# A change to a kernel

A Trainium2 kernel in raw Bass. Each change is traced through the code before it is run; then its result is given, and at the end why.

## The inputs

From the reference program:

~~~python
kernel_name = 'mk_macaron_d1_jaxref_r8_44e826'
~~~

The reference program's inputs, by name, type and shape:

~~~text
L0_attn_x: float32 [1, 2048, 128]
L0_attn_Wq: float32 [128, 128]
L0_attn_bq: float32 [128]
L0_attn_Wk: float32 [128, 128]
L0_attn_bk: float32 [128]
L0_attn_Wv: float32 [128, 128]
L0_attn_bv: float32 [128]
L0_attn_Wo: float32 [128, 128]
L0_attn_bo: float32 [128]
L0_ffn_ln1_w: float32 [128]
L0_ffn_ln2_w: float32 [128]
L0_ffn_wq: float32 [128, 128]
L0_ffn_wk: float32 [128, 64]
L0_ffn_wv: float32 [128, 64]
L0_ffn_wo: float32 [128, 128]
L0_ffn_router_w: float32 [128, 8]
L0_ffn_w_gate: float32 [8, 128, 448]
L0_ffn_w_up: float32 [8, 128, 448]
L0_ffn_w_down: float32 [8, 448, 128]
~~~

## The kernel

This version passes the check below. Parts that the changes do not touch are left out, as marked.

~~~python
import numpy as np
import concourse.bass as bass
from concourse import mybir
F32 = mybir.dt.float32
BF16 = mybir.dt.bfloat16
I32 = mybir.dt.int32
F16 = mybir.dt.float16
ALU = mybir.AluOpType
ACT = mybir.ActivationFunctionType
AX = mybir.AxisListType
T, D = 2048, 128
TT = T // 128
H, HD = 16, 8
HPG = 4
NG = H // HPG
CH = 512
NC = T // CH
TPC = CH // 128
# ... lines 19 to 25 stand in the diff
ONES = float(np.array([0x3F803F80], np.uint32).view(np.float32)[0])
LN_EPS, RMS_EPS = 1e-5, 1e-6
W_Q, W_QR, W_K, W_KR, W_V = range(5)
V_BO = 0
C_LN1, C_MUL, C_ADD, C_LN2 = 4, 5, 6, 7
TOPK = 2
NSLOT = (TOPK * T + E * 127) // 128
NK = TOPK * TT
SB, MB = 4, 3
BULK = 2 * NC
PB = 5
MD = 4
XR, OR = 8, 8
def core_schedule():
    chunks = [(0, 0), (0, 1), (1, 0), (1, 1), (0, 2), (0, 3), (1, 2), (1, 3)]
    for g in range(2, NG):
        chunks += [(g, c) for c in range(NC)]
    left = {g: max(j for j, ch in enumerate(chunks) if ch[0] == g) + 1 for g in range(NG)}
    todo = []
    for j, (g, c) in enumerate(chunks):
        units = []
        for qt in range(TPC):
            units += [(j, qt, h, 1, kc) for h in range(HPG) for kc in range(c)]
            some = min(HPG, TPC // (qt + 1))
            units += [(j, qt, h, some, c) for h in range(0, HPG, some)]
        todo += [("rowmax",) + u + (k == len(units) - 1,) for k, u in enumerate(units)]
    steps = [(j, kt) for j, (g, c) in enumerate(chunks) for kt in range(TPC * (c + 1))]
    events = []
    hop = 215.0
    pe = dve = act = 0.0
    banks = [0.0] * MB
    turn = done = 0
    split_due, late, ready = [], [], {}
    operands = [0.0, 0.0] + [float("inf")] * (NG - 2)
    def run_late(bank):
# ... lines 61 to 142 left out
            main(max(exp_at[HPG * s - 1] + hop + masking, sums_copied if pk == 0 else 0.0), 4 * n / 2.4 + 200,
                 min(j, len(chunks) - 1))
            values_at[s - 1] = pe
            events.append(("values", s - 1, pj, pk))
            if pj != j:
                events.append(("evacuate", pj))
                act = max(act, pe + hop) + 600
                sums_copied = act + hop
                late.append(("normalise", pj, act + hop))
    while late:
        run_late(turn % MB)
        turn += 1
    return chunks, events, pe
def macaron_kernel(nc, x_in, w5, b4, vecs, wo_w, rope, router, w_gate, w_up, w_down, out):
    def sb(name, shape, dt=F32):
        return nc.alloc_sbuf_tensor(name, shape, dt)
    xs = sb("xs", [128, TT, D])
    x1 = sb("x1", [128, TT, D])
    hT = sb("hT", [128, T])
    qa = sb("qa", [128, 2, HPG, T], BF16)
    ka = sb("ka", [128, 2, HPG, T], BF16)
    vv = sb("vv", [128, TT, H, HD + 1])
    probs = sb("probs", [128, 2, HPG, CH])
    rtab = probs[:, :, :, :].rearrange("p a h t -> p a (h t)")
    onat = sb("onat", [128, TT, D])
    arena = sb("arena", [128, 11 * CH])
    hn = onat
    def tmp(n):
        return arena[:, n * CH:(n + 1) * CH]
    otf = sb("otf", [128, 2, CH])
    rec = sb("rec", [128, 2, CH])
    w5s = otf[:, :, :].rearrange("p a t -> p (a t)")[:, 0:5 * D].rearrange("p (w d) -> p w d", w=5)
    b4s = sb("b4s", [128, 8])
    ln2s = sb("ln2s", [128, 1])
    vbc = sb("vbc", [128, 1, D])
# ... lines 178 to 184 stand in the diff
    moves = arena[:, mv0:mv0 + NK * NSLOT // 2].bitcast(F16).rearrange("p (k u) -> p k u", k=NK)
    xr0 = mv0 + NK * NSLOT // 2
    xring = arena[:, xr0:xr0 + XR * (D + TOPK)].rearrange("p (b c) -> p b c", b=XR)
    places = rtab[:, 0, :].bitcast(F16).rearrange("p (k c) -> p k c", k=NK)
    xt = hT[:, 0:2 * 128].rearrange("p (b t) -> p b t", b=2)
    obuf = hT[:, 256:256 + OR * D].rearrange("p (b d) -> p b d", b=OR)
    number = sb("number", [128, TOPK, TT])
    column = sb("column", [128, 128])
    choice = sb("choice", [128, NSLOT, TOPK])
    table = sb("table", [128, 1])
    slot_w = sb("slot_w", [128, XR + 1])
# ... lines 196 to 202 stand in the diff
    ones = sb("ones", [128, 1])
    every = sb("every", [128, 128], BF16)
    sooner = sb("sooner", [128, (TT + 1) * E], BF16)
    kstep = sb("kstep", [128, TT])
    jstep = sb("jstep", [128, NSLOT])
    before = sb("before", [128, E, E])
# ... lines 209 to 215 stand in the diff
    etf = sb("etf", [128, NSLOT])
    eti = sb("eti", [128, NSLOT], I32)
    identf = sb("identf", [128, 128])
    identb = sb("identb", [128, 128], BF16)
    mask_rows = sb("mask_rows", [128, 128], BF16)
    revi = sb("revi", [128, E], mybir.dt.int32)
    rev = sb("rev", [128, E])
    stats = sb("stats", [128, TT, 6])
    mv = sb("mv", [128, TT, 2])
    rst = sb("rst", [128, 4, TT])
    mpart = sb("mpart", [128, MD, HPG, TPC, NC])
    mx = sb("mx", [128, MD, 16])
    m3 = arena[0:16, CH:CH + MD * 3 * 64].bitcast(BF16).rearrange("p (j l t) -> p j l t", j=MD, l=3)
    mr = arena[0:16, 0:128]
    rden = sb("rden", [128, TPC, HPG, 1])
    gw = rec[:, :, :].rearrange("p a (b t e) -> p (a b) t e", t=TT, e=E)
    taken = rec[:, :, :].rearrange("p a t -> p (a t)")[:, 5 * TT * E:5 * TT * E + TT * E // 2].bitcast(BF16)
# ... lines 233 to 241 stand in the diff
    guard = nc.dram_tensor("guard", [MD, 3, 16, 128], BF16, kind="Internal").ap()
    tokens = nc.dram_tensor("tokens", [T, D + TOPK], F32, kind="Internal").ap()
    results = nc.dram_tensor("results", [TOPK * T, D], F32, kind="Internal").ap()
    weights_loaded = nc.alloc_semaphore("weights_loaded")
    router_loaded = nc.alloc_semaphore("router_loaded")
    weights_scaled = nc.alloc_semaphore("weights_scaled")
    sems = []
    def sem(name):
        s = nc.alloc_semaphore(name)
        sems.append(s)
        return s
    x_loaded = sem("x_loaded")
    const_ready = sem("const_ready")
    apart_set = sem("apart_set")
    apart_masked = sem("apart_masked")
    dve_s = sem("dve_s")
    pool_s = sem("pool_s")
    variance_ready = sem("variance_ready")
    table_loaded = [sem(f"table_loaded{c}") for c in range(NC)]
    x1_ready = sem("x1_ready")
    stats_ready = sem("stats_ready")
    roots_ready = sem("roots_ready")
    normed = sem("normed")
    tokens_turned = sem("tokens_turned")
    tokens_copied = sem("tokens_copied")
    projected = sem("projected")
    terms_ready = sem("terms_ready")
    rotated = sem("rotated")
    part0_ready = sem("part0_ready")
    remainder_ready = sem("remainder_ready")
    part1_ready = sem("part1_ready")
    part2_ready = sem("part2_ready")
    values_projected = sem("values_projected")
    values_ready = sem("values_ready")
    parts_stored = [sem(f"parts_stored{k}") for k in range(PB)]
# ... lines 277 to 298 left out
    dve_router_s = sem("dve_router_s")
# ... lines 300 to 327 left out
    expert_copied = sem("expert_copied")
    gate_up_ready = sem("gate_up_ready")
    silu_ready = sem("silu_ready")
    act_ready = sem("act_ready")
    down_copied = sem("down_copied")
    down_ready = sem("down_ready")
# ... lines 334 to 351 left out
    pbuf.append(rec[:, :, :].rearrange("p a t -> p (a t)")[:, 0:3 * CH // 2])
# ... lines 353 to 362 left out
    def load_operands(sp, g, cols, done):
        b, heads, rows = g % 2, slice(g * HPG, (g + 1) * HPG), 3 * HD
        for r in range(3):
            for src, at, dst in ((qsplit, 0, qa), (ksplit, r * HD, ka)):
                sp.dma_start(dst[r * rows:(r + 1) * rows, b, :, cols],
                             src.rearrange("l (i h) t -> (l i) h t", h=H)[at:at + rows, heads, cols]
# ... lines 369 to 373 left out
    with nc.Block() as block:
# ... lines 375 to 384 left out
        def _(pool):
# ... lines 386 to 390 left out
            pool.iota(revi[:, :], pattern=[[-1, E]], base=E, channel_multiplier=0).then_inc(pool_s, 1)
# ... lines 392 to 397 left out
            pool.iota(apart[:, 0, :], pattern=[[1, (TT + 1) * E]], base=-E, channel_multiplier=-1).then_inc(apart_set, 1)
# ... lines 399 to 406 left out
            pool.affine_select(out=before[:, :, :], in_=before[:, :, :], compare_op=ALU.is_ge, fill=1.0,
                               base=0, pattern=[[-1, E], [1, E]], channel_multiplier=0).then_inc(const_ready, 1)
# ... lines 409 to 420 left out
        def _(dve):
            dve.memset(vv[:, :, :, :], 1.0).then_inc(dve_s, 1)
            dve.wait_ge(apart_set, 1)
            dve.tensor_scalar(apart[:, 1, :], apart[:, 0, :], E - 1 - 2 ** 31, None, ALU.bitwise_and).then_inc(apart_masked, 1)
# ... lines 425 to 439 left out
                act.activation(key_guard(b), ones[64:96, 0:1].broadcast_to([32, HPG * T // 2]), ACT.Copy,
                               scale=ONES).then_inc(keys_guarded, 1)
            act.wait_ge(keys_guarded, 2)
    nc.all_engine_barrier(sems_to_clear=all_sems)
    for layer in range(NLAYER):
        with nc.Block() as block:
            @block.sync
            def _(sp):
                one = slice(layer, layer + 1)
                def load_table(c):
                    sp.dma_start(rtab[:, :, c * CH:(c + 1) * CH],
                                 rope[one].rearrange("o p a t -> (o p) a t")[:, :, c * CH:(c + 1) * CH]
                                 ).then_inc(table_loaded[c], 16)
                sp.wait_ge(variance_ready, 1)
                load_table(0)
                load_table(1)
                sp.dma_start(vbc[:, :, :].rearrange("p v d -> p (v d)"),
                             vecs[one].broadcast_to([128, D])).then_inc(vectors_loaded, 16)
                load_table(2)
                load_table(3)
                sp.dma_start(wos[:, :], wo_w[one].rearrange("o p d -> (o p) d")).then_inc(wo_loaded, 16)
                def load_first(c):
                    for i in (2 * c, 2 * c + 1):
                        sp.wait_ge(parts_stored[i % PB], stored(i))
                    load_operands(sp, 0, slice(c * CH, (c + 1) * CH), chunk_loaded[c])
                def load_second(c):
                    load_operands(sp, 1, slice(c * CH, (c + 1) * CH), second_loaded[c])
                for c in range(NC):
                    cols = slice(c * CH, (c + 1) * CH)
                    sp.wait_ge(part2_ready, 2 * c + 1)
                    sp.dma_start(qsplit[:, :, cols].rearrange("l p t -> p l t"), parts(2 * c)).then_inc(parts_stored[2 * c % PB], 16)
                    sp.wait_ge(part2_ready, 2 * c + 2)
                    sp.dma_start(ksplit[0:3, :, cols].rearrange("l p t -> p l t"),
                                 parts(2 * c + 1)).then_inc(parts_stored[(2 * c + 1) % PB], 16)
                    sp.dma_start(ksplit[3:5, :, cols].rearrange("l p t -> p l t"),
# ... lines 475 to 483 stand in the diff
                        g, c = chunks[j]
                        sp.wait_ge(guard_split, j + 1)
                        if j >= MD:
                            sp.wait_ge(guard_ready[j % MD], 16 * (j // MD))
                        sp.dma_start(guard[j % MD].rearrange("l r t -> r l t"), m3[:, j % MD, :, :]).then_inc(guard_stored[j % MD], 16)
                        sp.wait_ge(guard_stored[j % MD], 16 * (j // MD + 1))
                        sp.dma_start(qa[GUARD:GUARD + 3, g % 2, :, c * CH:(c + 1) * CH],
                                     guard[j % MD].rearrange("l (h q) t -> l h (q t)", h=HPG)).then_inc(guard_ready[j % MD], 16)
                        if j == 0:
                            sp.wait_ge(guard_zeroed, 1)
                            load_second(0)
                            load_second(1)
                        elif j == 2:
                            load_first(NC - 1)
# ... lines 498 to 508 stand in the diff
                sp.wait_ge(weights_scaled, 2)
                sp.dma_start(b4s[:, :], b4[one].rearrange("o p w -> (o p) w")).then_inc(next_loaded, 16)
                sp.wait_ge(output_normalised, len(chunks))
                sp.dma_start(w5s[:, :, :], w5[one].rearrange("o p w d -> (o p) w d")).then_inc(next_loaded, 16)
                sp.wait_ge(next_loaded, 32)
            @block.vector
            def _(dve):
                n = [0]
                def link(ins):
                    n[0] += 1
                    ins.then_inc(dve_s, 1)
                    dve.wait_ge(dve_s, n[0])
                dve.tensor_scalar(rst[:, 0, :], mv[:, :, 1], LN_EPS, None, ALU.add)
                dve.tensor_scalar(rst[:, 1, :], mv[:, :, 1], b4s[:, C_MUL:C_MUL + 1], b4s[:, C_ADD:C_ADD + 1],
                                  ALU.mult, ALU.add).then_inc(variance_ready, 1)
                dve.wait_ge(roots_ready, 1)
                link(dve.reciprocal(rst[:, 0:2, :], rst[:, 2:4, :]))
                def norms(c):
                    for t in range(TPC * c, TPC * (c + 1)):
                        dve.tensor_scalar(hn[:, t, :], xs[:, t, :], mv[:, t, 0:1], rst[:, 1, t:t + 1],
                                          ALU.subtract, ALU.mult).then_inc(normed, 1)
                for c in range(NC):
                    norms(c)
                def remainder(i):
                    rotation, rest = terms(i)
                    dve.wait_ge(part0_ready, i + 1)
                    dve.tensor_tensor(rest, rotation, parts(i)[:, 0, :], ALU.subtract).then_inc(remainder_ready, 1)
                for i in range(2 * NC):
                    c, which = i // 2, i % 2
                    if which == 0:
                        dve.wait_ge(table_loaded[c], 16)
                    if i >= 4:
                        dve.wait_ge(part2_ready, i - 3)
                    for k in (0, 1):
                        dve.wait_ge(projected, 2 * i + k + 1)
                        dve.scalar_tensor_tensor(terms(i)[k], ps[:, 2 + 2 * which + k, :],
                                                 b4s[:, 2 * which + k:2 * which + k + 1], rtab[:, k, c * CH:(c + 1) * CH],
                                                 ALU.add, ALU.mult).then_inc(terms_ready, 1)
# ... lines 547 to 554 left out
                def link(ins):
                    n[0] += 1
                    ins.then_inc(dve_core_s, 1)
                    dve.wait_ge(dve_core_s, n[0])
                for ev in events:
# ... lines 560 to 577 left out
                    elif kind == "maxout":
# ... lines 579 to 581 left out
                        src = ps[0:16, bank, 0:128]
                        link(dve.tensor_copy(m3[:, j % MD, 0, :], src))
                        dve.tensor_tensor(mr, src, m3[:, j % MD, 0, :], ALU.subtract).then_inc(filler_used, 1)
# ... lines 585 to 588 left out
                    elif kind == "normalise":
# ... lines 590 to 593 left out
                        dve.tensor_tensor(
                            onat[:, TPC * c:TPC * (c + 1), 32 * g:32 * g + 32].rearrange("p q (h i) -> p q h i", i=HD),
                            turned[:, :, :, 0:HD], rden[:, :, :, :].broadcast_to([128, TPC, HPG, HD]),
                            ALU.mult).then_inc(filler_used, 1)
# ... lines 598 to 603 left out
                    elif kind == "project":
                        c = ev[1]
                        rows = slice(TPC * c, TPC * (c + 1))
                        y = rec[:, 0, :].rearrange("p (t d) -> p t d", d=D)
# ... lines 608 to 613 left out
                        if layer == 1:
# ... lines 615 to 621 left out
                        if layer != 1:
                            dve.tensor_tensor(x1[:, rows, :], x1[:, rows, :], y, ALU.add).then_inc(residual_added, 1)
                            dve.wait_ge(residual_added, c + 1)
                            for k in range(TPC):
                                t = TPC * c + k
                                dve.tensor_tensor_reduce(rec[:, 1, k * D:(k + 1) * D], x1[:, t, :], x1[:, t, :],
                                                         1.0, 0.0, ALU.mult, ALU.add, rst[:, 2, t:t + 1]
# ... lines 629 to 631 left out
            def _(pool):
# ... lines 633 to 650 left out
                for ev in events:
                    if ev[0] == "scores":
                        _, s, j, kt, h = ev
                        if j == (NG - 1) * NC and kt == 0 and h == 0:
                            if layer == 0:
                                pool.wait_ge(router_loaded, 16)
                                pool.tensor_scalar(rts[:, :], rts[:, :], b4s[:, C_LN2:C_LN2 + 1], None,
                                                   ALU.mult).then_inc(weights_scaled, 1)
# ... lines 659 to 661 left out
                        if chunks[j] == (0, NC - 1) and kt == 0 and h == 0:
                            for t in range(TT):
                                pool.tensor_scalar(x1[:, t, :], xs[:, t, :], mv[:, t, 0:1], rst[:, 0, t:t + 1],
                                                   ALU.subtract, ALU.mult).then_inc(x1_ready, 1)
# ... lines 666 to 725 left out
            def _(pe):
                def turn_tokens(c):
                    for k in range(TPC):
# ... lines 729 to 732 left out
                        ins = pe.transpose(ps[:, c % 2, k * 128:(k + 1) * 128], hn[:, t, :], identf[:, :])
                    ins.then_inc(tokens_turned, 1)
                turn_tokens(0)
                for c in range(NC):
# ... lines 737 to 746 left out
                    for k in range(TPC):
                        t = TPC * c + k
                        ins = pe.matmul(ps[:, 6 + c % 2, k * 128:(k + 1) * 128], hT[:, t * 128:(t + 1) * 128],
                                        w5s[:, W_V, :], start=True, stop=True)
                    ins.then_inc(values_projected, 1)
# ... lines 752 to 755 left out
                def relay(c):
                    pe.wait_ge(residual_added, c + 1)
                    for k in range(TPC):
                        ins = pe.transpose(ps[:, c, k * 128:(k + 1) * 128], x1[:, TPC * c + k, :], identf[:, :])
                    ins.then_inc(rows_turned, 1)
                def logits(c):
                    pe.wait_ge(rows_copied, c + 1)
                    pe.wait_ge(weights_scaled, 1)
                    for t in range(TPC * c, TPC * (c + 1)):
                        pe.matmul(ps[:, 3, t * E:(t + 1) * E], hT[:, t * 128:(t + 1) * 128], rts[:, :], start=True, stop=True)
                last = max(k for k, ev in enumerate(events) if ev[0] == "values")
                for at, ev in enumerate(events):
# ... lines 768 to 781 left out
                    if kind == "rowmax":
# ... lines 783 to 790 left out
                        for k in range(some):
                            dst = ps[:, bank, k * n:(k + 1) * n]
                            ins = pe.matmul(dst, qa[0:KROWS, b, h0 + k, tile * 128:(tile + 1) * 128],
                                            ka[0:KROWS, b, h0 + k, kc * CH:kc * CH + n], start=True, stop=not diag)
                            if diag:
                                ins = pe.matmul(dst[:, n - 128:n], identb[:, :], mask_rows[:, :],
                                                start=False, stop=True)
                        ins.then_inc(filler_ready, 1)
# ... lines 799 to 802 left out
                    elif kind == "normalise":
                        j = ev[1]
                        pe.wait_ge(output_copied, j + 1)
                        for k in range(TPC):
                            ins = pe.transpose(ps[:, bank, k * 128:(k + 1) * 128],
                                               otf[:, j % 2, k * 128:(k + 1) * 128], identf[:, :])
                        ins.then_inc(filler_ready, 1)
                        written = mi
                    elif kind == "turn":
                        c = ev[1]
                        pe.wait_ge(filler_used, written)
                        for k in range(TPC):
                            ins = pe.transpose(ps[:, bank, k * 128:(k + 1) * 128], onat[:, TPC * c + k, :], identf[:, :])
                        ins.then_inc(filler_ready, 1)
                        written = mi
                    elif kind == "project":
                        c = ev[1]
                        pe.wait_ge(filler_used, written)
                        for k in range(TPC):
                            t = TPC * c + k
                            ins = pe.matmul(ps[:, bank, k * 128:(k + 1) * 128], hT[:, t * 128:(t + 1) * 128],
                                            wos[:, 0:D], start=True, stop=True)
                        ins.then_inc(filler_ready, 1)
# ... lines 826 to 832 left out
                    elif kind == "scores":
# ... lines 834 to 843 left out
                        dst = ps[:, u % SB, 0:n]
                        pe.matmul(dst, ka[0:KROWS, b, h, kt * 128:(kt + 1) * 128],
                                  qa[0:KROWS, b, h, c * CH + q0:(c + 1) * CH],
                                  start=True, stop=True).then_inc(scores_ready, 1)
                    elif kind == "values":
# ... lines 849 to 856 left out
                        for h in range(HPG):
                            ins = pe.matmul(ps[32 * h:32 * h + HD + 1, SB + MB, q0:CH],
                                            vv[:, kt, g * HPG + h, :], probs[:, s % 2, h, 0:CH - q0],
                                            start=kt == 0, stop=kt == TPC * (c + 1) - 1)
                        ins.then_inc(values_weighted, 1)
                logits(1)
                logits(2)
        with nc.Block() as block:
            @block.tensor
            def _(pe):
                if layer != 1:
                    pe.wait_ge(residual_added, NC)
                    for k in range(TPC):
                        t = TPC * (NC - 1) + k
                        ins = pe.transpose(ps[:, 4, k * 128:(k + 1) * 128], x1[:, t, :], identf[:, :])
                    ins.then_inc(h2_turned, 1)
                    pe.wait_ge(h2_copied, 1)
                    for k in range(TPC):
                        t = TPC * (NC - 1) + k
                        ins = pe.matmul(ps[:, 3, t * E:(t + 1) * E], hT[:, t * 128:(t + 1) * 128], rts[:, :],
                                        start=True, stop=True)
                    ins.then_inc(logits_ready, 1)
                    pe.wait_ge(taken_ready, 1)
                    pe.matmul(ps[:, 6, 0:128], taken, every[:, :], start=True, stop=True).then_inc(tiles_summed, 1)
                    pe.matmul(ps[:, 7, 0:TT * E], below[:, :], taken, start=True, stop=False)
                    pe.wait_ge(sums_ready, 1)
                    pe.matmul(ps[:, 7, 0:TT * E], per_tile[:, :], sooner[:, 0:TT * E], start=False, stop=True)
                    pe.matmul(ps[:, 7, TT * E:(TT + 1) * E], per_tile[:, :], sooner[:, TT * E:], start=True, stop=True).then_inc(ranks_ready, 1)
                    pe.wait_ge(moves_ready, 1)
                    for q in range(NK // 8):
                        pe.wait_ge(places_ready, q + 1)
                        for k in range(8 * q, 8 * q + 8):
                            ins = pe.matmul(ps[:, 4, 0:NSLOT], places[:, k, :], moves[:, k, :],
                                            start=k == 0, stop=k == NK - 1)
                    ins.then_inc(slots_ready, 1)
            @block.scalar
            def _(act):
                if layer != 1:
# ... lines 895 to 903 left out
            def _(dve):
                if layer != 1:
                    n = [0]
                    def link(ins):
                        n[0] += 1
                        ins.then_inc(dve_router_s, 1)
                        dve.wait_ge(dve_router_s, n[0])
                    dve.tensor_scalar(rst[:, 2, :], rst[:, 2, :], 1.0 / D, RMS_EPS, ALU.mult, ALU.add).then_inc(squares_ready, 1)
# ... lines 912 to 916 left out
                    lg = ps[:, 3, 0:TT * E].rearrange("p (t e) -> p t e", e=E)
                    shape = [128, TT, E]
# ... lines 919 to 921 left out
                    def pick(src, dst, peak, at):
                        link(dve.tensor_reduce(gs[:, peak, :], src, axis=AX.X, op=ALU.max))
                        link(dve.tensor_tensor(gw[:, 7, :, :], src, wide(peak), ALU.is_equal))
                        link(dve.tensor_tensor(gw[:, 7, :, :], gw[:, 7, :, :], revb, ALU.mult))
                        link(dve.tensor_reduce(gs[:, at, :], gw[:, 7, :, :], axis=AX.X, op=ALU.max))
                        link(dve.tensor_tensor(dst, revb, wide(at), ALU.is_equal))
                    pick(lg, gw[:, 2, :, :], 2, 3)
                    link(dve.scalar_tensor_tensor(gw[:, 3, :, :], gw[:, 2, :, :], MASKED, lg, ALU.mult, ALU.add))
                    pick(gw[:, 3, :, :], gw[:, 4, :, :], 4, 3)
                    dve.tensor_tensor(taken.rearrange("p (t e) -> p t e", e=E), gw[:, 2, :, :], gw[:, 4, :, :],
# ... lines 932 to 934 left out
                    dve.tensor_tensor(gs[:, 5, :], gs[:, 5, :], rst[:, 3, :], ALU.mult).then_inc(gap_ready, 1)
# ... lines 936 to 940 left out
                    dve.tensor_scalar(top_w[:, :, 0], gs[:, 2, :], 0.5, None, ALU.mult)
                    dve.scalar_tensor_tensor(top_w[:, :, 1], gs[:, 2, :], 0.5, gs[:, 0, :], ALU.mult, ALU.mult).then_inc(weights_ready, 1)
                    dve.wait_ge(ranks_ready, 1)
                    total = ps[:, 7, TT * E:(TT + 1) * E].rearrange("p (o e) -> p o e", o=1)
                    over = rw[:, 0:E * TT].rearrange("p (e k) -> p e k", e=E)
                    link(dve.tensor_tensor(over, total.rearrange("p o e -> p e o").broadcast_to([128, E, TT]),
                                           kstep[:, :].rearrange("p (o k) -> p o k", o=1).broadcast_to([128, E, TT]),
                                           ALU.is_gt))
                    link(dve.tensor_reduce(cnt[:, 0, :], over, axis=AX.X, op=ALU.add))
                    tri = rw[:, 0:E * E].rearrange("p (e f) -> p e f", e=E)
                    link(dve.tensor_tensor(tri, cnt[:, 0:1, :].broadcast_to([128, E, E]), before[:, :, :], ALU.mult))
                    link(dve.tensor_reduce(cnt[:, 1, :], tri, axis=AX.X, op=ALU.add))
                    link(dve.tensor_tensor(cnt[:, 2, :], cnt[:, 0, :], cnt[:, 1, :], ALU.add))
                    link(dve.tensor_scalar(cnt[:, 3, :], cnt[:, 1, :], 128.0, None, ALU.mult))
                    link(dve.tensor_tensor(gw[:, 6, :, :], ps[:, 7, 0:TT * E].rearrange("p (t e) -> p t e", e=E),
                                           cnt[:, 3:4, :].broadcast_to([128, TT, E]), ALU.add))
                    link(dve.tensor_tensor(gw[:, 3, :, :], gw[:, 6, :, :], gw[:, 2, :, :], ALU.mult))
                    link(dve.tensor_tensor(gw[:, 7, :, :], gw[:, 6, :, :], gw[:, 4, :, :], ALU.mult))
# ... lines 959 to 978 left out
                    dve.tensor_tensor(moves, hit, each(number[:, :, :].rearrange("p k t -> p (k t)"), NSLOT),
                                      ALU.mult).then_inc(moves_ready, 1)
                    for q in range(1, NK // 8):
                        place(q)
                    past = rw[:, 0:NSLOT * E].rearrange("p (j e) -> p j e", e=E)
                    link(dve.tensor_tensor(past, jstep[:, :].rearrange("p (j o) -> p j o", o=1).broadcast_to([128, NSLOT, E]),
                                           cnt[:, 2:3, :].broadcast_to([128, NSLOT, E]), ALU.is_ge))
                    link(dve.tensor_reduce(etf[:, :], past, axis=AX.X, op=ALU.add))
                    dve.tensor_scalar(eti[:, :], etf[:, :], float(E - 1), None, ALU.min).then_inc(experts_found, 1)
                    dve.wait_ge(slots_ready, 1)
                    found = ps[:, 4, 0:NSLOT]
                    link(dve.tensor_copy(slot_f[:, 0, :], found))
                    link(dve.scalar_tensor_tensor(slot_f[:, 1, :], slot_f[:, 0, :], -1.0, slot_f[:, 0, :], ALU.mult, ALU.max))
                    dve.tensor_scalar(from_row[:, :], slot_f[:, 1, :], -1.0, 0.0, ALU.add, ALU.max).then_inc(rows_found, 1)
                    dve.tensor_scalar(choice[:, :, 0], slot_f[:, 0, :], 0.0, None, ALU.is_gt)
                    dve.tensor_scalar(choice[:, :, 1], slot_f[:, 0, :], 0.0, None, ALU.is_lt)
                    dve.tensor_scalar(slot_f[:, 2, :], slot_f[:, 0, :], 0.0, float(T), ALU.is_lt, ALU.mult)
                    link(dve.tensor_scalar(slot_f[:, 3, :], slot_f[:, 0, :], 0.0, float(TOPK * T + 1), ALU.is_equal, ALU.mult))
                    link(dve.tensor_tensor(slot_f[:, 2, :], slot_f[:, 2, :], slot_f[:, 1, :], ALU.add))
                    link(dve.scalar_tensor_tensor(slot_f[:, 1, :], slot_f[:, 2, :], -1.0, slot_f[:, 3, :], ALU.add, ALU.add))
                    dve.tensor_scalar(to_row[:, :], slot_f[:, 1, :], 0.0, None, ALU.max).then_inc(targets_found, 1)
            @block.sync
            def _(sp):
                if layer != 1:
# ... lines 1003 to 1007 left out
            def _(pool):
                if layer != 1:
                    def gather(u):
# ... lines 1011 to 1013 left out
                        pool.indirect_dma_start(xring[:, u % XR, :], None, tokens,
                                                bass.IndirectOffsetOnAxis(ap=from_row[:, u:u + 1], axis=0)
# ... lines 1016 to 1019 left out
                        gather(u)
                    pool.wait_ge(targets_found, 1)
                    for u in range(NSLOT):
                        if u + XR - 2 < NSLOT:
                            gather(u + XR - 2)
                        pool.wait_ge(out_copied, u + 1)
                        pool.indirect_dma_start(results, bass.IndirectOffsetOnAxis(ap=to_row[:, u:u + 1], axis=0),
                                                obuf[:, u % OR, :], None, bounds_check=TOPK * T - 1,
                                                oob_is_err=False).then_inc(results_stored[u % OR], 16)
                    for k in range(XR):
                        pool.wait_ge(tile_loaded[k], 16 * len(range(k, NSLOT, XR)))
                    for k in range(OR):
                        pool.wait_ge(results_stored[k], 16 * len(range(k, NSLOT, OR)))
                    pool.dma_reset(swdge_sems)
            @block.sync
            def _(sp):
                if layer != 1:
                    for k in range(OR):
                        sp.wait_ge(results_stored[k], 16 * len(range(k, NSLOT, OR)))
                    for c in range(NC):
                        rows = slice(c * CH, (c + 1) * CH)
                        sp.dma_start(arena[:, rows].rearrange("p (t d) -> p t d", d=D),
                                     results[0:T, :].rearrange("(p t) d -> p t d", p=128)[:, TPC * c:TPC * (c + 1), :]
                                     ).then_inc(results_loaded[c], 16)
                if layer == NLAYER - 1:
                    for c in range(NC):
                        sp.wait_ge(residual_added, NC + c + 1)
                        sp.dma_start(out[c * CH:(c + 1) * CH, :].rearrange("(t p) d -> p t d", p=128),
                                     xs[:, TPC * c:TPC * (c + 1), :]).then_inc(output_stored, 16)
                    sp.wait_ge(output_stored, 16 * NC)
            @block.tensor
            def _(pe):
                def turn(u):
                    pe.wait_ge(tile_loaded[u % XR], 16 * (u // XR + 1))
                    if u:
# ... lines 1055 to 1061 stand in the diff
                        if 1 <= i and i + 1 < NSLOT:
                            turn(i + 1)
                        if i < NSLOT:
# ... lines 1065 to 1090 stand in the diff
                    act.wait_ge(tile_turned, u + 1)
                    if u >= 2:
                        act.wait_ge(gate_up_ready, 2 * (u - 1))
                    act.activation(xt[:, u % 2, :], ps[:, 7, 0:128], ACT.Copy).then_inc(tile_copied, 1)
                if layer != 1:
                    def copy_expert(u):
                        expert = act.value_load(eti[0:1, u:u + 1], min_val=0, max_val=E - 1)
                        if u >= 2:
# ... lines 1099 to 1105 stand in the diff
                    act.activation(table[:, :], ones[:, 0:1], ACT.Silu)
                    copy_turned(0)
                    for i in range(NSLOT):
                        if 1 <= i and i + 1 < NSLOT:
                            copy_turned(i + 1)
# ... lines 1111 to 1118 stand in the diff
                        act.wait_ge(results_stored[k], 16 * len(range(k, NSLOT, OR)))
                    for c in range(NC):
                        rows = slice(T + c * CH, T + (c + 1) * CH)
                        act.dma_start(arena[:, rows].rearrange("p (t d) -> p t d", d=D),
                                      results[T:2 * T, :].rearrange("(p t) d -> p t d", p=128)[:, TPC * c:TPC * (c + 1), :]
                                      ).then_inc(seconds_loaded[c], 16)
                    for c in range(NC):
                        act.wait_ge(mean_ready, c + 1)
                        for t in range(TPC * c, TPC * (c + 1)):
                            act.activation(onat[:, t, :], xs[:, t, :], ACT.Square,
                                           bias=gs[:, 1, t:t + 1], accum_out=gs[:, 2, t:t + 1]).then_inc(variance_summed, 1)
            @block.vector
            def _(dve):
                if layer != 1:
                    dve.wait_ge(h2_ready, TT)
                    for c in range(NC):
                        rows = slice(TPC * c, TPC * (c + 1))
                        dve.scalar_tensor_tensor(x1[:, rows, :], x1[:, rows, :], 0.5, xs[:, rows, :],
                                                 ALU.mult, ALU.add).then_inc(halved, 1)
                    def weight(u):
                        dve.wait_ge(tile_loaded[u % XR], 16 * (u // XR + 1))
                        if u:
                            dve.wait_ge(weight_found, u)
                        dve.tensor_tensor_reduce(product[:, :], xring[:, u % XR, D:D + TOPK], choice[:, u, :],
                                                 1.0, 0.0, ALU.mult, ALU.add, slot_w[:, u % XR:u % XR + 1]
                                                 ).then_inc(weight_found, 1)
                    def copy_down(u):
# ... lines 1146 to 1167 stand in the diff
                            u = i - 1
                            dve.wait_ge(weight_found, u + 1)
                            dve.wait_ge(down_ready, u + 1)
                            if u >= OR:
                                dve.wait_ge(results_stored[u % OR], 16 * (u // OR))
                            dve.tensor_scalar(obuf[:, u % OR, :], ps[:, 4 + u % 2, 0:D], slot_w[:, u % XR:u % XR + 1], None,
                                              ALU.mult).then_inc(out_copied, 1)
                        if i + 1 < NSLOT:
                            copy_down(i + 1)
                    sums, minus_mean, squares = gs[:, 0, :], gs[:, 1, :], gs[:, 2, :]
                    dve.wait_ge(halved, NC)
                    for c in range(NC):
                        rows = slice(TPC * c, TPC * (c + 1))
                        dve.wait_ge(results_loaded[c], 16)
                        dve.tensor_tensor(x1[:, rows, :], x1[:, rows, :],
                                          arena[:, c * CH:(c + 1) * CH].rearrange("p (t d) -> p t d", d=D),
                                          ALU.add).then_inc(sum_ready, 1)
                        dve.wait_ge(seconds_loaded[c], 16)
                        dve.wait_ge(sum_ready, c + 1)
                        for t in range(TPC * c, TPC * (c + 1)):
                            dve.tensor_tensor_reduce(xs[:, t, :], x1[:, t, :], arena[:, T + t * D:T + (t + 1) * D],
                                                     1.0, 0.0, ALU.add, ALU.add, sums[:, t:t + 1]).then_inc(stats_ready, 1)
                        dve.wait_ge(stats_ready, TPC * (c + 1))
                        dve.tensor_scalar(minus_mean[:, rows], sums[:, rows], -1.0 / D, None, ALU.mult).then_inc(mean_ready, 1)
                        dve.tensor_scalar(mv[:, rows, 0], sums[:, rows], 1.0 / D, None, ALU.mult).then_inc(residual_added, 1)
                    dve.wait_ge(variance_summed, TT)
                    dve.tensor_scalar(mv[:, :, 1], squares, 1.0 / D, None, ALU.mult).then_inc(mean_ready, 1)
                    dve.wait_ge(mean_ready, NC + 1)
        nc.all_engine_barrier(sems_to_clear=all_sems)
def rotary_tables():
    i = np.arange(HD // 2, dtype=np.float32)
    pos = np.arange(T, dtype=np.float32)
    ffn = pos[:, None] * (np.float32(1.0) / np.float32(10000.0) ** (2 * i / np.float32(HD)))[None, :]
    att = pos[:, None] * (np.float32(10000.0) ** (np.float32(-2.0) * i / np.float32(HD)))[None, :]
    tabs = []
# ... lines 1203 to 1209 left out
def kernel(**inputs):
# ... lines 1211 to 1235 left out
    arrays = {
# ... lines 1237 to 1243 left out
        "router": v[f + "router_w"],
        "w_gate": v[f + "w_gate"],
        "w_up": v[f + "w_up"],
        "w_down": v[f + "w_down"],
# ... lines 1248 to 1255 left out
~~~

## The check

Each version is built for the chip and then run in the instruction-level simulator with its race detector on. The run must end, and the outputs must be finite and agree with the reference within bounds. A version can fail by a data race, a semaphore race, a deadlock, NaN or inf, wrong values, a read of memory that it has not written, or a refusal by the build. The simulator fills memory that was never written with NaN and refuses most reads of bytes that still belong to an earlier tile.

## Change 1, to the kernel above

~~~diff
--- before.py
+++ after.py
@@ -19,7 +19,8 @@
 KROWS = 96
 GUARD = 9 * HD
 E, M = 8, 448
-MC, MR = 4, 112
+MC, MR = M // 128, M % 128
+MF = MC * 128
 NLAYER = 3
 SCALE = float(1.0 / np.sqrt(np.float32(HD)))
 MASKED = -1e30
@@ -178,7 +179,7 @@
     wos = sb("wos", [128, D + 1])
     rts = sb("rts", [128, E])
     wgu = sb("wgu", [128, E, 2 * M])
-    wds = sb("wds", [128, E, MC, D])
+    wds = sb("wds", [128, E, MC + 1, D])
     h2 = arena[:, 0:TT * (D + TOPK)].rearrange("p (t d) -> p t d", d=D + TOPK)
     top_w = h2[:, :, D:D + TOPK]
     mv0 = TT * (D + TOPK)
@@ -196,7 +197,6 @@
     product = sb("product", [128, TOPK])
     posr = sb("posr", [128, 2, NK])
     posb = sb("posb", [128, 2, NK], I32)
-    slot_f = sb("slot_f", [128, 4, NSLOT])
     to_row = sb("to_row", [128, NSLOT], I32)
     from_row = sb("from_row", [128, NSLOT], I32)
     below = sb("below", [128, 128], BF16)
@@ -209,7 +209,6 @@
     inti = arena[:, 0:NSLOT + TT + NK + 128 + 2 * (TT + 1) * E].bitcast(I32)
     apart = inti[:, NSLOT + TT + NK + 128:].rearrange("p (a n) -> p a n", a=2)
     per_tile = sb("per_tile", [128, 128], BF16)
-    rw = sb("rw", [128, NSLOT * E])
     cnt = sb("cnt", [128, 4, E])
     posf = sb("posf", [128, TOPK, TT])
     posi = sb("posi", [128, TOPK, TT], I32)
@@ -233,9 +232,12 @@
     gs = sb("gs", [128, 6, TT])
     ps = nc.alloc_psum_tensor("ps", [128, 8, CH], F32)
     pflat = probs[:, :, :, :].rearrange("p a h t -> p (a h t)")
-    sgb = [pflat[0:MR, i * CH:(i + 1) * CH] for i in (0, 1)]
-    atb = [pflat[0:MR, i * CH:(i + 1) * CH] for i in (2, 3)]
-    wdown = rec[:, :, :].rearrange("p a (k d) -> p a k d", k=MC)
+    sgb = [pflat[:, i * CH:(i + 1) * CH] for i in (0, 1)]
+    atb = [pflat[:, i * CH:(i + 1) * CH] for i in (2, 3)]
+    wdown = rec[:, :, :].rearrange("p a (k d) -> p a k d", d=D)
+    wrest = pflat[0:MR, 4 * CH + 4 * M:4 * CH + 4 * M + 2 * D].rearrange("p (b d) -> p b d", b=2)
+    rw = pflat[:, 4 * CH:4 * CH + NSLOT * E]
+    slot_f = pflat[:, 4 * CH + 2 * M:4 * CH + 2 * M + 4 * NSLOT].rearrange("p (a j) -> p a j", a=4)
     wcur = pflat[:, 4 * CH:4 * CH + 4 * M].rearrange("p (b m) -> p b m", b=2)
     qsplit = nc.dram_tensor("qsplit", [3, 128, T], BF16, kind="Internal").ap()
     ksplit = nc.dram_tensor("ksplit", [5, 128, T], BF16, kind="Internal").ap()
@@ -475,9 +477,15 @@
                                  parts(2 * c + 1)[:, 0:2, :]).then_inc(parts_stored[(2 * c + 1) % PB], 16)
                     if c:
                         load_first(c - 1)
-                bulk = [(rts[:, :], router), (wgu[:, :, 0:M], w_gate.rearrange("e d m -> d e m")),
-                        (wgu[:, :, M:2 * M], w_up.rearrange("e d m -> d e m")),
-                        (wds[0:MR, :, :, :], w_down.rearrange("e (c p) d -> p e c d", p=MR))]
+                gate, up = w_gate.rearrange("e d m -> d e m"), w_up.rearrange("e d m -> d e m")
+                bulk = [(rts[:, :], router),
+                        (wgu[:, :, 0:MF], gate[:, :, 0:MF]),
+                        (wgu[:, :, MF:2 * MF], up[:, :, 0:MF]),
+                        (wgu[:, :, 2 * MF:2 * MF + MR], gate[:, :, MF:M]),
+                        (wgu[:, :, 2 * MF + MR:2 * M], up[:, :, MF:M]),
+                        (wds[0:MR, :, MC, :], w_down[:, MF:M, :].rearrange("e p d -> p e d"))]
+                bulk += [(wds[:, :, k, :], w_down[:, k * 128:(k + 1) * 128, :].rearrange("e p d -> p e d"))
+                         for k in range(MC)]
                 for ev in events:
                     if ev[0] == "maxout":
                         j = ev[1]
@@ -498,11 +506,11 @@
                             load_second(2)
                         elif j == 3:
                             load_second(3)
-                        if BULK <= j < BULK + len(bulk):
-                            dst, src = bulk[j - BULK]
-                            loaded = weights_loaded if j > BULK else router_loaded
-                            if layer == 0:
-                                sp.dma_start(dst, src).then_inc(loaded, 16)
+                        if layer == 0 and j == BULK:
+                            sp.dma_start(*bulk[0]).then_inc(router_loaded, 16)
+                        if layer == 0 and BULK < j <= BULK + len(bulk) // 2:
+                            for dst, src in bulk[2 * (j - BULK) - 1:2 * (j - BULK) + 1]:
+                                sp.dma_start(dst, src).then_inc(weights_loaded, 16)
                     elif ev[0] == "reload" and ev[1] + 2 < NG:
                         sp.wait_ge(guard_zeroed, ev[1] + 2)
                         load_operands(sp, ev[1] + 2, slice(0, T), group_loaded[ev[1] + 2])
@@ -1055,7 +1063,7 @@
                         pe.wait_ge(tile_copied, u)
                     pe.transpose(ps[:, 7, 0:128], xring[:, u % XR, 0:D], identf[:, :]).then_inc(tile_turned, 1)
                 if layer != 1:
-                    pe.wait_ge(weights_loaded, 48)
+                    pe.wait_ge(weights_loaded, 16 * (MC + 5))
                     pe.wait_ge(weights_scaled, 2)
                     turn(0)
                     for i in range(NSLOT + 1):
@@ -1065,26 +1073,31 @@
                             pe.wait_ge(expert_copied, i + 1)
                             pe.wait_ge(tile_copied, i + 1)
                             if i >= 2:
-                                pe.wait_ge(act_ready, i - 1)
-                            for b in (0, 1):
-                                for k in range(MC):
-                                    ins = pe.matmul(ps[0:MR, 2 * (i % 2) + b, k * 128:(k + 1) * 128],
-                                                    wcur[:, i % 2, b * M + k * MR:b * M + (k + 1) * MR],
-                                                    xt[:, i % 2, :], start=True, stop=True)
-                                ins.then_inc(gate_up_ready, 1)
+                                pe.wait_ge(act_ready, 2 * (i - 1))
+                            for k in range(MC):
+                                pe.matmul(ps[:, 2 * (i % 2), k * 128:(k + 1) * 128],
+                                          wcur[:, i % 2, k * 128:(k + 1) * 128], xt[:, i % 2, :],
+                                          start=True, stop=True)
+                            pe.matmul(ps[:, 2 * (i % 2), MF:MF + 128], wcur[:, i % 2, 2 * MF:2 * M],
+                                      xt[:, i % 2, :], start=True, stop=True).then_inc(gate_up_ready, 1)
+                            for k in range(MC):
+                                ins = pe.matmul(ps[:, 2 * (i % 2) + 1, k * 128:(k + 1) * 128],
+                                                wcur[:, i % 2, MF + k * 128:MF + (k + 1) * 128],
+                                                xt[:, i % 2, :], start=True, stop=True)
+                            ins.then_inc(gate_up_ready, 1)
                         if i == 0:
                             turn(1)
                         if i >= 1:
                             u = i - 1
-                            pe.wait_ge(down_copied, u + 1)
-                            pe.wait_ge(act_ready, u + 1)
+                            pe.wait_ge(down_copied, 2 * (u + 1))
+                            pe.wait_ge(act_ready, 2 * (u + 1))
                             if u >= 2:
                                 pe.wait_ge(out_copied, u - 1)
                             for k in range(MC):
-                                ins = pe.matmul(ps[:, 4 + u % 2, 0:D], atb[u % 2][:, k * 128:(k + 1) * 128],
-                                                wdown[0:MR, u % 2, k, :],
-                                                start=k == 0, stop=k == MC - 1)
-                            ins.then_inc(down_ready, 1)
+                                pe.matmul(ps[:, 4 + u % 2, 0:D], atb[u % 2][:, k * 128:(k + 1) * 128],
+                                          wdown[:, u % 2, k, :], start=k == 0, stop=False)
+                            pe.matmul(ps[:, 4 + u % 2, 0:D], atb[u % 2][0:MR, MF:MF + 128],
+                                      wrest[:, u % 2, :], start=False, stop=True).then_inc(down_ready, 1)
             @block.scalar
             def _(act):
                 def copy_turned(u):
@@ -1099,7 +1112,7 @@
                             act.wait_ge(gate_up_ready, 2 * (u - 1))
                         act.activation(wcur[:, u % 2, :], wgu[:, bass.ds(expert, 1), :].rearrange("p o m -> p (o m)"),
                                        ACT.Copy, scale=ln2s[:, 0:1]).then_inc(expert_copied, 1)
-                    act.wait_ge(weights_loaded, 48)
+                    act.wait_ge(weights_loaded, 16 * (MC + 5))
                     act.wait_ge(experts_found, 1)
                     copy_expert(0)
                     copy_expert(1)
@@ -1111,8 +1124,8 @@
                             copy_expert(i + 1)
                         act.wait_ge(gate_up_ready, 2 * i + 1)
                         if i >= 2:
-                            act.wait_ge(act_ready, i - 1)
-                        act.activation(sgb[i % 2], ps[0:MR, 2 * (i % 2), :], ACT.Silu).then_inc(silu_ready, 1)
+                            act.wait_ge(act_ready, 2 * (i - 1))
+                        act.activation(sgb[i % 2], ps[:, 2 * (i % 2), :], ACT.Silu).then_inc(silu_ready, 1)
                         if i == 0:
                             copy_turned(1)
                     for k in range(OR):
@@ -1146,22 +1159,27 @@
                         expert = dve.value_load(eti[0:1, u:u + 1], min_val=0, max_val=E - 1)
                         if u >= 2:
                             dve.wait_ge(down_ready, u - 1)
-                        dve.tensor_copy(wdown[0:MR, u % 2, :, :].rearrange("p k d -> p (k d)"),
-                                        wds[0:MR, bass.ds(expert, 1), :, :].rearrange("p o k d -> p (o k d)")
+                        dve.tensor_copy(wdown[:, u % 2, 0:MC, :].rearrange("p k d -> p (k d)"),
+                                        wds[:, bass.ds(expert, 1), 0:MC, :].rearrange("p o k d -> p (o k d)")
+                                        ).then_inc(down_copied, 1)
+                        dve.tensor_copy(wrest[:, u % 2, :],
+                                        wds[0:MR, bass.ds(expert, 1), MC, :].rearrange("p o d -> p (o d)")
                                         ).then_inc(down_copied, 1)
                     dve.wait_ge(experts_found, 1)
-                    dve.wait_ge(weights_loaded, 48)
+                    dve.wait_ge(weights_loaded, 16 * (MC + 5))
                     dve.wait_ge(targets_found, 1)
                     copy_down(0)
                     weight(0)
                     for i in range(NSLOT + 1):
                         if i < NSLOT:
                             dve.wait_ge(silu_ready, i + 1)
-                            dve.wait_ge(gate_up_ready, 2 * i + 2)
                             if i >= 2:
                                 dve.wait_ge(down_ready, i - 1)
-                            dve.tensor_tensor(atb[i % 2], sgb[i % 2], ps[0:MR, 2 * (i % 2) + 1, :],
-                                              ALU.mult).then_inc(act_ready, 1)
+                            dve.tensor_tensor(atb[i % 2][0:MR, MF:CH], sgb[i % 2][0:MR, MF:CH],
+                                              ps[MR:2 * MR, 2 * (i % 2), MF:CH], ALU.mult).then_inc(act_ready, 1)
+                            dve.wait_ge(gate_up_ready, 2 * i + 2)
+                            dve.tensor_tensor(atb[i % 2][:, 0:MF], sgb[i % 2][:, 0:MF],
+                                              ps[:, 2 * (i % 2) + 1, 0:MF], ALU.mult).then_inc(act_ready, 1)
                             if i + 1 < NSLOT:
                                 weight(i + 1)
                         if i >= 1:
~~~

### Trace

1. The hunks, in order.
 - MC, MR become 3, 64; MF = 384.
 - `wds` is [128, 8, 4, 128], the same size as before.
 - The `slot_f` and `rw` allocations are removed.
 - `sgb`/`atb` get 128 rows; `wdown` keeps 4 blocks of D; `wrest`, `rw` and `slot_f` become views of `pflat` (`probs`).
 - The bulk load becomes nine DMAs, indexed by j.
 - PE: the wait on `weights_loaded`, the gate/up matmuls (banks 0..3), the down matmuls (banks 4, 5), and the counts of `act_ready` and `down_copied`.
 - ACT: waits, and the Silu on 128 rows.
 - DVE: two copies per expert and two products per tile.

2. Bulk load. `bulk` has 6 + 3 = 9 entries. Entry 0 goes at j = 8. For j = 9, 10, 11, 12 the slices are [1:3], [3:5], [5:7], [7:9], which is eight DMAs or 128 in total. All three waiters ask `16 * (MC + 5)` = 128. There are 16 chunks, so j = 12 exists. Only the full total is awaited, so shared counting between DMAs does no harm.

3. Weight layout. `wgu` columns: gate 0..383, up 384..767, gate rest 768..831, up rest 832..895. All 896 are written. `wds[:, :, 0:3, :]` has 128 rows from w_down rows 0..383, and block 3 has rows 0..63 from 384..447. Rows 64..127 of block 3 are never written. Is one of them read? The copies take `0:MC` on all rows and `wds[0:MR, ..., MC, :]`, so none is.

4. PE gate/up, i = 0: bank 0 columns 0..383 hold gate, and columns 384..511 come from `wcur[:, 0, 768:896]`: rows 0..63 gate rest, rows 64..127 up rest. Bank 1 columns 0..383 hold up. Silu reads all of bank 0, every byte of it written. The increments are 2i+1 and 2i+2, in matmul order, and the Trainium skill's TensorE page says matmuls complete in program order. i = 1 uses banks 2 and 3. i = 2 returns to bank 0 after `act_ready` 2, which is both products of tile 0. For i = 38 the wait is 74, tiles 0..36. Column 511 is the last of a bank, so each output stays within its bank.

5. DVE product. The first product takes `sgb` rows 0..63 and `ps[64:128, bank, 384:512]`, writing rows 0..63. Is a start at 0 against a start at 64 legal? The hang and refusal described in the skill's VectorE page concern two SBUF inputs in different quadrants; here one input is PSUM, and only one. fp32 starts are aligned. The wait on `silu_ready` i+1 implies that the gate bank's matmuls and ACT's read are done. PE may still be writing bank 2(i%2)+1, a different bank. The second product waits for `gate_up_ready` 2i+2, and it reads columns 0..383 only, which were written.

6. Down, u = 0: `down_copied` 2 and `act_ready` 2. The three matmuls contract over 128 rows, the last over 64 with `start=False`, `stop=True`. That sums 448 terms. `down_copied` gives two per expert: 2(u+1) matches. `copy_down(2)` waits `down_ready` 1, so `wdown` and `wrest` slot 0 are free. `sgb` for i = 2 waits `act_ready` 2, and `atb` for i = 2 waits `down_ready` 1. These counts agree.

7. Address map of `pflat` (4096 floats). `places` is `rtab[:, 0, :]` as F16, floats 0..2047; `sgb`/`atb` lie there too. `wcur` is 2048..3839: slot 0 at 2048..2943, slot 1 at 2944..3839. `wrest` is 3840..4095, ending exactly at the end. NSLOT = 5112 // 128 = 39. `rw` is 2048..2359, inside `wcur` slot 0. `slot_f` starts at 2048 + 896 = 2944 and holds 156 floats, so 2944..3099, inside `wcur` slot 1.

8. `rw` against earlier users: its first use, `over`, follows `dve.wait_ge(ranks_ready, 1)`, which PE gives after all its attention matmuls that read `probs`. Against the later user: the last read of `past` is the `tensor_reduce` into `etf`, linked, and then `eti` gives `experts_found`. ACT writes `wcur` only after `act.wait_ge(experts_found, 1)`. `rw` is ordered on both sides.

9. `slot_f`: does the same semaphore cover it? DVE order is: `eti ... .then_inc(experts_found, 1)`, then `dve.wait_ge(slots_ready, 1)`, then `tensor_copy(slot_f[:, 0, :], found)`, and on through `choice` and slots 1, 2, 3 to `to_row ... .then_inc(targets_found, 1)`. All `slot_f` traffic is after `experts_found`. ACT runs:
 - `act.wait_ge(weights_loaded, 128)`, satisfied by the bulk load;
 - `act.wait_ge(experts_found, 1)`;
 - `copy_expert(0)` writes 2048..2943;
 - `copy_expert(1)` writes 2944..3839.
 In `copy_expert` the only other wait is for `u >= 2`. So for u = 1 nothing makes ACT wait for `targets_found`, and nothing makes DVE wait for `expert_copied` or finish first. The write by ACT to 2944..3099 and the DVE writes and reads of `slot_f` are unordered.

10. Could another path order them? The tile path `copy_turned(0)` needs a gather, hence `rows_found`, but it comes after both expert copies on ACT. ACT's router lines 895-903 are left out. They precede the wait on `experts_found` on that queue. The printed gate is `experts_found`, and nothing printed orders ACT behind `targets_found`. In time the two also meet: at about 0.83 ns per element, `copy_expert(0)` takes roughly a microsecond, and DVE needs some ten linked short operations after `slots_ready`, so `copy_expert(1)` likely lands among them. Before the change `slot_f` was its own tensor, so this early prefetch was harmless.

11. `wrest` (3840..4095) and `wdown` (`rec`) are written by DVE after its own wait on `targets_found`, following the last routing reads. `taken` in `rec` was read by PE before `ranks_ready`. No hazard there.

12. Weighing: the arithmetic, layout and new counts hold. The one fault is the overlap of `slot_f` with `wcur` slot 1, open in layer 0 and present on every schedule as an unordered pair. Corrupted `to_row` or expert weights could follow, but the race detector should meet the access pair first. The forecast is a data race between ACT's `copy_expert(1)` and DVE's `slot_f` operations.

Verdict before the run: it fails with a data race (chance of passing: 6 in 100).

### Result

The version failed with a data race.

~~~text
RaceCondition: Single-core race (core 0)
WRITE(probs) without proper synchronization with prior op READ(probs) which is DVE instruction #863, but this WRITE is only synchronized with DVE instructions through #856.
Prior Instruction I-7902 : DVE TensorScalarPtr out=[dt.float32@probs_set+3061:[[4096, 128], [1, 39]]] in=[dt.float32@probs_set+2944:[[4096, 128], [1, 39]], 0, 4097] op0=AluOpType.is_equal reverse0=False op1=AluOpType.mult reverse1=False apply_transpose=False is_tensor_scalar_addr=False is_scalar_tensor_tensor=False is_tensor_tensor_scan=False negate_second_output=False  update:S[dve_router_s]++1
Current Instruction I-9100 : ACT Activation out=[dt.float32@probs_set+2944:[[4096, 128], [1, 896]]] in=[dt.float32@wgu_set:R[Activation_tmp_9098][[7168, 128], [1, 896]], 0, dt.float32@ln2s_set:[[1, 128], [1, 1]], 0] func=ActivationFunctionType.Copy  update:S[expert_copied]++1
~~~

## Trying a fix

Step 9 found this. `experts_found` is the DVE increment ACT has seen, #856; the prior #863 reads `slot_f[:, 0, :]` at 2944 and writes 3061. ACT's 896-float write at 2944 is `copy_expert(1)`. Placing `slot_f` in `wrest`'s columns leaves only DVE writes there, already fenced by `targets_found`.

~~~diff
--- before.py
+++ after.py
@@ -238,5 +238,5 @@
     wrest = pflat[0:MR, 4 * CH + 4 * M:4 * CH + 4 * M + 2 * D].rearrange("p (b d) -> p b d", b=2)
     rw = pflat[:, 4 * CH:4 * CH + NSLOT * E]
-    slot_f = pflat[:, 4 * CH + 2 * M:4 * CH + 2 * M + 4 * NSLOT].rearrange("p (a j) -> p a j", a=4)
+    slot_f = pflat[:, 4 * CH + 4 * M:4 * CH + 4 * M + 4 * NSLOT].rearrange("p (a j) -> p a j", a=4)
     wcur = pflat[:, 4 * CH:4 * CH + 4 * M].rearrange("p (b m) -> p b m", b=2)
     qsplit = nc.dram_tensor("qsplit", [3, 128, T], BF16, kind="Internal").ap()
~~~

`slot_f` now fills floats 3840 to 3995, clear of both `wcur` slots and inside the 4096. Only `copy_down` later writes there, after DVE waits for `targets_found`, whose increment follows every `slot_f` access. No wait or count changes, so no new deadlock can arise. The remaining risks are a left-out use of those columns and a fault in the expert loop that the early race hid; the counts recounted there agree. Chance of passing: 88 in 100.

The patched version passed the check.

The run confirms that moving `slot_f` to 3840..3995 clears the race and that the repacked version passes; the patched version was not run on a chip. The patch cures the fault and gives nothing up. Waiting for `targets_found` before `copy_expert(1)` would mend it too, but would order that copy after all of the slot work. "Leaves only DVE writes there" and "Only `copy_down` later writes there" hold from the routing to the end of one layer. Earlier in the layer `load_table` writes those columns through `rtab`, and PE's attention matmuls read them as `probs` before `slots_ready`. The next layer's `load_table` comes after `all_engine_barrier`.

## Why change 1 failed

The rule comes from the message and the code: a wait must cover the last access to the shared bytes, not just some earlier instruction of the same engine. Before the change `slot_f` had its own allocation, so the early expert copies touched none of its bytes. The Trainium skill's architecture page calls unsynchronised access to one memory a real hazard. A chip could lose slot data or expert weights; this was not run.

The trace in hindsight. Step 9 decided it, with the address map of step 7. Both hold.

Step 10 has one false count: "some ten linked short operations after `slots_ready`". Ten DVE operations run through `targets_found`, but only five are wrapped in `link`. Its "likely lands among them" was a timing guess. Its doubt about the left-out router lines of ACT is settled by the message, since ACT was ordered only through DVE #856.

Recounted and correct: 39 slots, 128 for the weights, `rw` at 2048..2359. The patched version changes only the `slot_f` offset, so the repacked matmuls, the split product and the `rw` view pass the check together as they stand.

To carry over. When a private scratch tensor becomes a view of a shared buffer, list every other read and write of those bytes. Check that each is ordered either before the scratch's first write or after its final access, including the first trips of a prefetch that skip the in-loop wait.
